# Output-projection schedule for the odd layers: step assignment, the test for running ahead of the value products, and the matching TensorE and VectorE order

A Trainium2 kernel in raw Bass, reviewed for correctness before it was run.

## The reference

~~~python
import numpy as np
import jax
import jax.numpy as jnp
def _softmax(x, axis=-1):
    return jax.nn.softmax(x, axis=axis)
def _gelu(x):
    return jax.nn.gelu(x, approximate=True)
def _silu(x):
    return jax.nn.silu(x)
def _sigmoid(x):
    return jax.nn.sigmoid(x)
def _layernorm(x, axis=-1, eps=1e-05):
    m = jnp.mean(x, axis=axis, keepdims=True)
    v = jnp.var(x, axis=axis, keepdims=True)
    return (x - m) / jnp.sqrt(v + eps)
def _scatter_add(tgt, idx, src, axis=0):
    return tgt.at[idx].add(src)
def _segment_sum(src, seg, n):
    return jax.ops.segment_sum(src, seg, n)
kernel_name = 'mk_xattn_seq_d4_seqx_r2_bda3bf'
def setup_inputs(seed: int=0):
    np.random.seed(seed)
    _w = jnp.asarray
    def _rec_inputs():
        import jax
        import jax.numpy as jnp
        _rk = jax.random.key(seed)
        x = -0.000125 + 0.9999 * jax.random.normal(jax.random.fold_in(_rk, 1), (8, 512, 512), jnp.float32)
        _lenS = 512 - jax.random.randint(jax.random.fold_in(_rk, 7), (8,), 0, max(1, 512 // 4) + 1, jnp.int32)
        _lenS2 = 77 - jax.random.randint(jax.random.fold_in(_rk, 8), (8,), 0, max(1, 77 // 4) + 1, jnp.int32)
        _ctx_2048P = jax.random.normal(jax.random.fold_in(_rk, 11), (8, 16, 1024), jnp.float32)
        _ctx_2048c = jax.random.dirichlet(jax.random.fold_in(_rk, 511), 0.3 * jnp.ones((16,), jnp.float32), (8, 77))
        _ctx_2048t = jnp.einsum('bsk,bkd->bsd', _ctx_2048c, _ctx_2048P)
        _ctx_2048t = _ctx_2048t * jax.lax.rsqrt(jnp.mean(jnp.square(_ctx_2048t)) + 1e-12) * 0.953939
        ctx_2048 = 5.36139e-06 + 1.00015 * (_ctx_2048t + 0.3 * jax.random.normal(jax.random.fold_in(_rk, 611), (8, 77, 1024), jnp.float32))
        _validS = jnp.arange(512)[None, :] < _lenS[:, None]
        _validS2 = jnp.arange(77)[None, :] < _lenS2[:, None]
        _causal = jnp.tril(jnp.ones((512, 512), dtype=bool))
        mask_S_fk1 = jnp.where(_validS[0], 1.0, 0.0).astype(jnp.float32)
        mask_S_fk0 = jnp.where(_validS[0], 0.0, 1.0).astype(jnp.float32)
        return (x, ctx_2048, mask_S_fk1, mask_S_fk0)
    x, ctx_2048, mask_S_fk1, mask_S_fk0 = _rec_inputs()
    def _L0_xattn_setup():
        import jax, jax.numpy as jnp
        import numpy as np
        HEADS = 16
        HEAD_DIM = 64
        SUPPRESS = 20.0
        key = jax.random.key(seed)
        ks = jax.random.split(key, 8)
        B, HW, C, T, CT = (8, 2048, 512, 77, 1024)
        inner = HEADS * HEAD_DIM
        scale = 0.02
        return {'hidden_states': jax.random.normal(ks[0], (B, HW, C), jnp.float32), 'encoder_hidden_states': jax.random.normal(ks[1], (B, T, CT), jnp.float32), 'mask_A': (jax.random.uniform(ks[2], (HW,)) > 0.5).astype(jnp.float32), 'mask_B': (jax.random.uniform(ks[3], (HW,)) > 0.5).astype(jnp.float32), 'Wq': jax.random.normal(ks[4], (C, inner), jnp.float32) * scale, 'Wk': jax.random.normal(ks[5], (CT, inner), jnp.float32) * scale, 'Wv': jax.random.normal(ks[6], (CT, inner), jnp.float32) * scale, 'Wo': jax.random.normal(ks[7], (inner, C), jnp.float32) * scale, 'bo': jnp.zeros((C,), jnp.float32), 'token_indices_A': jnp.array([2, 3], dtype=jnp.int64), 'token_indices_B': jnp.array([5, 6], dtype=jnp.int64)}
    _L0_xattn_all = _L0_xattn_setup()
    _L0_xattn_in = {k: v for k, v in _L0_xattn_all.items() if k in ('Wq', 'Wk', 'Wv', 'Wo', 'bo', 'token_indices_A', 'token_indices_B')}
    del _L0_xattn_all
    def _L1_xattn_setup():
        import jax, jax.numpy as jnp
        import numpy as np
        D_MODEL = 512
        N_HEADS = 16
        N_KV_HEADS = 4
        HEAD_DIM = D_MODEL // N_HEADS
        SPEAKER_DIM = 1024
        EPS = 1e-05
        def rmsnorm(x, w, eps=EPS):
            xf = x.astype(jnp.float32)
            inv = jax.lax.rsqrt(jnp.mean(xf * xf, axis=-1, keepdims=True) + eps)
            return (xf * inv).astype(x.dtype) * w
        key = jax.random.key(seed)
        ks = jax.random.split(key, 7)
        B, T, S = (4, 1024, 256)
        x = jax.random.normal(ks[0], (B, T, D_MODEL), dtype=jnp.float32)
        cond = jax.random.normal(ks[1], (B, S, SPEAKER_DIM), dtype=jnp.float32)
        sq = 0.02
        wq = jax.random.normal(ks[2], (D_MODEL, N_HEADS * HEAD_DIM), dtype=jnp.float32) * sq
        wk = jax.random.normal(ks[3], (SPEAKER_DIM, N_KV_HEADS * HEAD_DIM), dtype=jnp.float32) * sq
        wv = jax.random.normal(ks[4], (SPEAKER_DIM, N_KV_HEADS * HEAD_DIM), dtype=jnp.float32) * sq
        wo = jax.random.normal(ks[5], (N_HEADS * HEAD_DIM, D_MODEL), dtype=jnp.float32) * sq
        norm_w = jnp.ones((D_MODEL,), dtype=jnp.float32)
        return {'x': x, 'cond': cond, 'wq': wq, 'wk': wk, 'wv': wv, 'wo': wo, 'norm_w': norm_w}
    _L1_xattn_all = _L1_xattn_setup()
    _L1_xattn_in = {k: v for k, v in _L1_xattn_all.items() if k in ('wq', 'wk', 'wv', 'wo', 'norm_w')}
    del _L1_xattn_all
    def _L2_xattn_setup():
        import jax, jax.numpy as jnp
        import numpy as np
        HEADS = 16
        HEAD_DIM = 64
        SUPPRESS = 20.0
        key = jax.random.key(seed)
        ks = jax.random.split(key, 8)
        B, HW, C, T, CT = (8, 2048, 512, 77, 1024)
        inner = HEADS * HEAD_DIM
        scale = 0.02
        return {'hidden_states': jax.random.normal(ks[0], (B, HW, C), jnp.float32), 'encoder_hidden_states': jax.random.normal(ks[1], (B, T, CT), jnp.float32), 'mask_A': (jax.random.uniform(ks[2], (HW,)) > 0.5).astype(jnp.float32), 'mask_B': (jax.random.uniform(ks[3], (HW,)) > 0.5).astype(jnp.float32), 'Wq': jax.random.normal(ks[4], (C, inner), jnp.float32) * scale, 'Wk': jax.random.normal(ks[5], (CT, inner), jnp.float32) * scale, 'Wv': jax.random.normal(ks[6], (CT, inner), jnp.float32) * scale, 'Wo': jax.random.normal(ks[7], (inner, C), jnp.float32) * scale, 'bo': jnp.zeros((C,), jnp.float32), 'token_indices_A': jnp.array([2, 3], dtype=jnp.int64), 'token_indices_B': jnp.array([5, 6], dtype=jnp.int64)}
    _L2_xattn_all = _L2_xattn_setup()
    _L2_xattn_in = {k: v for k, v in _L2_xattn_all.items() if k in ('Wq', 'Wk', 'Wv', 'Wo', 'bo', 'token_indices_A', 'token_indices_B')}
    del _L2_xattn_all
    def _L3_xattn_setup():
        import jax, jax.numpy as jnp
        import numpy as np
        D_MODEL = 512
        N_HEADS = 16
        N_KV_HEADS = 4
        HEAD_DIM = D_MODEL // N_HEADS
        SPEAKER_DIM = 1024
        EPS = 1e-05
        def rmsnorm(x, w, eps=EPS):
            xf = x.astype(jnp.float32)
            inv = jax.lax.rsqrt(jnp.mean(xf * xf, axis=-1, keepdims=True) + eps)
            return (xf * inv).astype(x.dtype) * w
        key = jax.random.key(seed)
        ks = jax.random.split(key, 7)
        B, T, S = (4, 1024, 256)
        x = jax.random.normal(ks[0], (B, T, D_MODEL), dtype=jnp.float32)
        cond = jax.random.normal(ks[1], (B, S, SPEAKER_DIM), dtype=jnp.float32)
        sq = 0.02
        wq = jax.random.normal(ks[2], (D_MODEL, N_HEADS * HEAD_DIM), dtype=jnp.float32) * sq
        wk = jax.random.normal(ks[3], (SPEAKER_DIM, N_KV_HEADS * HEAD_DIM), dtype=jnp.float32) * sq
        wv = jax.random.normal(ks[4], (SPEAKER_DIM, N_KV_HEADS * HEAD_DIM), dtype=jnp.float32) * sq
        wo = jax.random.normal(ks[5], (N_HEADS * HEAD_DIM, D_MODEL), dtype=jnp.float32) * sq
        norm_w = jnp.ones((D_MODEL,), dtype=jnp.float32)
        return {'x': x, 'cond': cond, 'wq': wq, 'wk': wk, 'wv': wv, 'wo': wo, 'norm_w': norm_w}
    _L3_xattn_all = _L3_xattn_setup()
    _L3_xattn_in = {k: v for k, v in _L3_xattn_all.items() if k in ('wq', 'wk', 'wv', 'wo', 'norm_w')}
    del _L3_xattn_all
    return {'x': x, 'ctx_2048': ctx_2048, 'mask_S_fk1': mask_S_fk1, 'mask_S_fk0': mask_S_fk0, 'L0_xattn_Wq': _L0_xattn_in['Wq'], 'L0_xattn_Wk': _L0_xattn_in['Wk'], 'L0_xattn_Wv': _L0_xattn_in['Wv'], 'L0_xattn_Wo': _L0_xattn_in['Wo'], 'L0_xattn_bo': _L0_xattn_in['bo'], 'L0_xattn_token_indices_A': _L0_xattn_in['token_indices_A'], 'L0_xattn_token_indices_B': _L0_xattn_in['token_indices_B'], 'L1_xattn_wq': _L1_xattn_in['wq'], 'L1_xattn_wk': _L1_xattn_in['wk'], 'L1_xattn_wv': _L1_xattn_in['wv'], 'L1_xattn_wo': _L1_xattn_in['wo'], 'L1_xattn_norm_w': _L1_xattn_in['norm_w'], 'L2_xattn_Wq': _L2_xattn_in['Wq'], 'L2_xattn_Wk': _L2_xattn_in['Wk'], 'L2_xattn_Wv': _L2_xattn_in['Wv'], 'L2_xattn_Wo': _L2_xattn_in['Wo'], 'L2_xattn_bo': _L2_xattn_in['bo'], 'L2_xattn_token_indices_A': _L2_xattn_in['token_indices_A'], 'L2_xattn_token_indices_B': _L2_xattn_in['token_indices_B'], 'L3_xattn_wq': _L3_xattn_in['wq'], 'L3_xattn_wk': _L3_xattn_in['wk'], 'L3_xattn_wv': _L3_xattn_in['wv'], 'L3_xattn_wo': _L3_xattn_in['wo'], 'L3_xattn_norm_w': _L3_xattn_in['norm_w']}
def reference(x, ctx_2048, mask_S_fk1, mask_S_fk0, L0_xattn_Wq, L0_xattn_Wk, L0_xattn_Wv, L0_xattn_Wo, L0_xattn_bo, L0_xattn_token_indices_A, L0_xattn_token_indices_B, L1_xattn_wq, L1_xattn_wk, L1_xattn_wv, L1_xattn_wo, L1_xattn_norm_w, L2_xattn_Wq, L2_xattn_Wk, L2_xattn_Wv, L2_xattn_Wo, L2_xattn_bo, L2_xattn_token_indices_A, L2_xattn_token_indices_B, L3_xattn_wq, L3_xattn_wk, L3_xattn_wv, L3_xattn_wo, L3_xattn_norm_w):
    import jax
    import jax.numpy as jnp
    def _L0_xattn_ref(hidden_states, encoder_hidden_states, mask_A, mask_B, Wq, Wk, Wv, Wo, bo, token_indices_A, token_indices_B):
        import jax, jax.numpy as jnp
        import numpy as np
        HEADS = 16
        HEAD_DIM = 64
        SUPPRESS = 20.0
        B, HW, C = hidden_states.shape
        T = encoder_hidden_states.shape[1]
        residual = hidden_states
        q = hidden_states @ Wq
        k = encoder_hidden_states @ Wk
        v = encoder_hidden_states @ Wv
        q = q.reshape(B, HW, HEADS, HEAD_DIM).transpose(0, 2, 1, 3)
        k = k.reshape(B, T, HEADS, HEAD_DIM).transpose(0, 2, 1, 3)
        v = v.reshape(B, T, HEADS, HEAD_DIM).transpose(0, 2, 1, 3)
        scale = HEAD_DIM ** (-0.5)
        logits = jnp.einsum('bhqd,bhkd->bhqk', q, k) * scale
        suppress_A_in = 1.0 - mask_A
        suppress_B_in = 1.0 - mask_B
        col_bias = jnp.zeros((HW, T), logits.dtype)
        col_bias = col_bias.at[:, token_indices_A].set((-SUPPRESS * suppress_A_in)[:, None])
        col_bias = col_bias.at[:, token_indices_B].set((-SUPPRESS * suppress_B_in)[:, None])
        logits = logits + col_bias[None, None, :, :]
        probs = jax.nn.softmax(logits, axis=-1)
        out = jnp.einsum('bhqk,bhkd->bhqd', probs, v)
        out = out.transpose(0, 2, 1, 3).reshape(B, HW, HEADS * HEAD_DIM)
        out = out @ Wo + bo
        out = out + residual
        return out
    def _L1_xattn_ref(x, cond, wq, wk, wv, wo, norm_w):
        import jax, jax.numpy as jnp
        import numpy as np
        D_MODEL = 512
        N_HEADS = 16
        N_KV_HEADS = 4
        HEAD_DIM = D_MODEL // N_HEADS
        SPEAKER_DIM = 1024
        EPS = 1e-05
        def rmsnorm(x, w, eps=EPS):
            xf = x.astype(jnp.float32)
            inv = jax.lax.rsqrt(jnp.mean(xf * xf, axis=-1, keepdims=True) + eps)
            return (xf * inv).astype(x.dtype) * w
        B, T, _ = x.shape
        S = cond.shape[1]
        n_rep = N_HEADS // N_KV_HEADS
        residual = x
        xn = rmsnorm(x, norm_w)
        q = (xn @ wq).reshape(B, T, N_HEADS, HEAD_DIM)
        k = (cond @ wk).reshape(B, S, N_KV_HEADS, HEAD_DIM)
        v = (cond @ wv).reshape(B, S, N_KV_HEADS, HEAD_DIM)
        qg = q.reshape(B, T, N_KV_HEADS, n_rep, HEAD_DIM)
        scale = 1.0 / np.sqrt(HEAD_DIM).astype(np.float32)
        scores = jnp.einsum('btgrd,bsgd->bgrts', qg, k) * scale
        attn = jax.nn.softmax(scores.astype(jnp.float32), axis=-1).astype(q.dtype)
        out = jnp.einsum('bgrts,bsgd->btgrd', attn, v).reshape(B, T, N_HEADS * HEAD_DIM)
        return residual + out @ wo
    def _L2_xattn_ref(hidden_states, encoder_hidden_states, mask_A, mask_B, Wq, Wk, Wv, Wo, bo, token_indices_A, token_indices_B):
        import jax, jax.numpy as jnp
        import numpy as np
        HEADS = 16
        HEAD_DIM = 64
        SUPPRESS = 20.0
        B, HW, C = hidden_states.shape
        T = encoder_hidden_states.shape[1]
        residual = hidden_states
        q = hidden_states @ Wq
        k = encoder_hidden_states @ Wk
        v = encoder_hidden_states @ Wv
        q = q.reshape(B, HW, HEADS, HEAD_DIM).transpose(0, 2, 1, 3)
        k = k.reshape(B, T, HEADS, HEAD_DIM).transpose(0, 2, 1, 3)
        v = v.reshape(B, T, HEADS, HEAD_DIM).transpose(0, 2, 1, 3)
        scale = HEAD_DIM ** (-0.5)
        logits = jnp.einsum('bhqd,bhkd->bhqk', q, k) * scale
        suppress_A_in = 1.0 - mask_A
        suppress_B_in = 1.0 - mask_B
        col_bias = jnp.zeros((HW, T), logits.dtype)
        col_bias = col_bias.at[:, token_indices_A].set((-SUPPRESS * suppress_A_in)[:, None])
        col_bias = col_bias.at[:, token_indices_B].set((-SUPPRESS * suppress_B_in)[:, None])
        logits = logits + col_bias[None, None, :, :]
        probs = jax.nn.softmax(logits, axis=-1)
        out = jnp.einsum('bhqk,bhkd->bhqd', probs, v)
        out = out.transpose(0, 2, 1, 3).reshape(B, HW, HEADS * HEAD_DIM)
        out = out @ Wo + bo
        out = out + residual
        return out
    def _L3_xattn_ref(x, cond, wq, wk, wv, wo, norm_w):
        import jax, jax.numpy as jnp
        import numpy as np
        D_MODEL = 512
        N_HEADS = 16
        N_KV_HEADS = 4
        HEAD_DIM = D_MODEL // N_HEADS
        SPEAKER_DIM = 1024
        EPS = 1e-05
        def rmsnorm(x, w, eps=EPS):
            xf = x.astype(jnp.float32)
            inv = jax.lax.rsqrt(jnp.mean(xf * xf, axis=-1, keepdims=True) + eps)
            return (xf * inv).astype(x.dtype) * w
        B, T, _ = x.shape
        S = cond.shape[1]
        n_rep = N_HEADS // N_KV_HEADS
        residual = x
        xn = rmsnorm(x, norm_w)
        q = (xn @ wq).reshape(B, T, N_HEADS, HEAD_DIM)
        k = (cond @ wk).reshape(B, S, N_KV_HEADS, HEAD_DIM)
        v = (cond @ wv).reshape(B, S, N_KV_HEADS, HEAD_DIM)
        qg = q.reshape(B, T, N_KV_HEADS, n_rep, HEAD_DIM)
        scale = 1.0 / np.sqrt(HEAD_DIM).astype(np.float32)
        scores = jnp.einsum('btgrd,bsgd->bgrts', qg, k) * scale
        attn = jax.nn.softmax(scores.astype(jnp.float32), axis=-1).astype(q.dtype)
        out = jnp.einsum('bgrts,bsgd->btgrd', attn, v).reshape(B, T, N_HEADS * HEAD_DIM)
        return residual + out @ wo
    x = _L0_xattn_ref(x, ctx_2048, mask_S_fk1, mask_S_fk0, L0_xattn_Wq, L0_xattn_Wk, L0_xattn_Wv, L0_xattn_Wo, L0_xattn_bo, L0_xattn_token_indices_A, L0_xattn_token_indices_B)
    x = _L1_xattn_ref(x, ctx_2048, L1_xattn_wq, L1_xattn_wk, L1_xattn_wv, L1_xattn_wo, L1_xattn_norm_w)
    x = _L2_xattn_ref(x, ctx_2048, mask_S_fk1, mask_S_fk0, L2_xattn_Wq, L2_xattn_Wk, L2_xattn_Wv, L2_xattn_Wo, L2_xattn_bo, L2_xattn_token_indices_A, L2_xattn_token_indices_B)
    x = _L3_xattn_ref(x, ctx_2048, L3_xattn_wq, L3_xattn_wk, L3_xattn_wv, L3_xattn_wo, L3_xattn_norm_w)
    return x
_drawn_inputs = setup_inputs
def setup_inputs(seed=0):
    import zlib
    import numpy as np
    out = dict(_drawn_inputs(seed))
    spreads = {'L0_xattn_bo': (0.0, 0.1),
     'L1_xattn_norm_w': (1.0, 0.6),
     'L2_xattn_bo': (0.0, 0.1),
     'L3_xattn_norm_w': (1.0, 0.6)}
    factors = {'mask_S_fk1': 8.0,
     'mask_S_fk0': 8.0,
     'L0_xattn_Wq': 2.781,
     'L0_xattn_Wk': 2.748,
     'L1_xattn_wq': 3.772,
     'L1_xattn_wk': 3.719,
     'L2_xattn_Wq': 2.685,
     'L3_xattn_wq': 3.782,
     'L3_xattn_wk': 3.756}
    for name, (base, spread) in spreads.items():
        noise = np.random.default_rng([zlib.crc32(name.encode()), seed]).standard_normal(out[name].shape)
        drawn = base * np.exp(spread * noise) if base else spread * noise
        out[name] = jnp.asarray(drawn.astype(out[name].dtype))
    for name, factor in factors.items():
        out[name] = (out[name] * factor).astype(out[name].dtype)
    return out
~~~

## The kernel before

This version passed the check below.

Parts that the change does not touch are left out, as marked.

~~~python
from collections import namedtuple
from contextlib import ExitStack
import concourse.bass as bass
from concourse import mybir
F32 = mybir.dt.float32
F32R = mybir.dt.float32r
I32 = mybir.dt.int32
ALU = mybir.AluOpType
ACT = mybir.ActivationFunctionType
AX_X = mybir.AxisListType.X
P = 128
B, TOK, D = 8, 512, 512
CTX, CW = 77, 1024
ROWS = B * CTX
KC = CW // P
XC = D // P
PAIRS = 2
GROUPS, GH = 4, 4
TILES = TOK // P
SC = GH * CTX
PART = 2048
BLK = 256
HALF = ROWS // 2
SUPPRESS, EPS = 20.0, 1e-5
VROWS = [min(P, ROWS - P * r) for r in range(-(-ROWS // P))]
class Kind:
    def __init__(self, name, heads_wide, kv_blocks, pieces, out_chunks):
        self.name = name
        self.Q = heads_wide
        self.blocks = kv_blocks
        self.pieces = pieces
        self.O = out_chunks
        self.DH = 128 * heads_wide // GH
        self.key_dmas = 2 if name == "A" else GH
TWICE = 2
REST_A, REST_B = 32, 64
PAIR = 2 * CTX
def value_pieces(outs):
    blocks, pieces = [], []
    if outs == 2:
        for m in range(2):
            first, rest = len(blocks), len(blocks) + 1
            blocks += [(m, m), (TWICE, m)]
            row = P - (PAIR - REST_A)
            pieces += [(2 * m, 0, CTX, first, 0, (0, 2)), (2 * m + 1, 0, P - CTX, first, CTX, (0, 2))]
            pieces += [(2 * m + 1, P - CTX, CTX, rest, REST_A * slot + row, parts)
                       for slot, parts in enumerate(((0, 1), (1, 2), (0, 1)))]
        return blocks, pieces
    blocks = [(0, 0), (1, 0), (TWICE, 0)]
    for n in range(2):
        for h in range(GH):
            lo, hi = max(h * CTX, n * P), min((h + 1) * CTX, n * P + P)
            if lo < hi:
                pieces.append((h, lo - h * CTX, hi - h * CTX, n, lo - n * P, (0, 2)))
    row, t0 = 2 * P - (SC - REST_B), 2 * P - (GH - 1) * CTX
    pieces += [(GH - 1, t0, CTX, TWICE, row, (0, 2)), (GH - 1, t0, CTX, TWICE, 64 + row, (0, 1))]
    return blocks, pieces
KIND_A = Kind("A", 2, *value_pieces(2), 8)
KIND_B = Kind("B", 1, *value_pieces(1), 4)
RING = 3
UNITS = B * GROUPS
NU = 4 * UNITS
BATCHES = 4 * B
STEPS = NU + 2
SPLIT_AT = ((0, 1), (2, 3), (), ())
SQUARE_AT = ((0, 1), (2,), (3,), ())
QUARTER = PART // 4
WEIGHTS = [("woA0", 0, 2, (0, 0, 1, 1)), ("woA1", 0, 3, (2, 2, 3, 3)),
           ("wqB", 0, 0, (29, 29, 30, 30)), ("woB", 0, 1, (32, 33, 34, 35)),
           ("wqA0", 1, 2, (36, 37, 38, 39)), ("wqA1", 1, 3, (40, 41, 42, 43)),
           ("woA0", 1, 0, (63, 64, 65, 65)), ("woA1", 1, 1, (67, 67, 68, 68)),
           ("wqB", 1, 2, (93, 93, 94, 94)), ("woB", 1, 3, (96, 97, 98, 99))]
PIECES = [(name, p, part, c, at[c]) for name, p, part, at in WEIGHTS for c in range(4)]
def kind(u):
    return KIND_B if u // UNITS % 2 else KIND_A
def part_of_queries(layer):
    return (0, 0, 2, 2)[layer]
def part_of_outputs(layer):
    return (2, 1, 0, 3)[layer]
class Plan:
    def __init__(self):
        queries = [("q", 0, m) for m in range(kind(0).Q)]
        acc = []
        for s in range(STEPS):
            if s + 1 < NU:
                queries += [("q", s + 1, m) for m in range(kind(s + 1).Q)]
            if self.stats_at(s) is not None:
                queries.append(("stats", self.stats_at(s)))
            projections = [("proj", gb, m) for gb, m in self.projections(s)]
            if self.ahead(s):
                acc += projections
            if 0 <= s - 2 < NU:
                acc += [("pv", s - 2, m) for m in range(kind(s - 2).Q)]
            if not self.ahead(s):
                acc += projections
        self.q = {item: n for n, item in enumerate(queries)}
        self.acc = {item: n for n, item in enumerate(acc)}
        self.q_splits = {item: n for n, item in enumerate(i for i in queries if i[0] == "q")}
        self.o_splits = {item: n for n, item in enumerate(i for i in acc if i[0] == "pv")}
    def late(self, s):
        found = self.projections(s) if s >= 0 else []
        return found[-1:] if s < NU and kind(s).name == "B" and not self.ahead(s) else []
    def ahead(self, s):
        return 2 * GROUPS <= s < NU and s % (2 * UNITS) == UNITS + 2
    def early(self, s):
        return s < 2 or s + 1 < NU and kind(s + 1) is not kind(s)
    def projections(self, s):
        found = []
        for gb in range(max(0, s // GROUPS - 3), min(BATCHES - 1, s // GROUPS + 1)):
            layer, b = divmod(gb, B)
            for m in range(XC):
                at = GROUPS * gb + 5
                if layer % 2 and b < B - 1:
                    at += m
                elif layer == 1:
                    at += m // 2
                elif layer % 2 == 0 and b == B - 1:
                    at += m // 2
                if at == s:
                    found.append((gb, m))
        return found
    def gathered(self, u):
        return u - UNITS * (u // (2 * UNITS)) + 1
    def rest_later(self, u):
        return kind(u).name == "A" and u + 2 < NU and kind(u + 2).name == "A"
    def biased(self, u, t):
        return TILES * (u - UNITS * (u // (2 * UNITS))) + t + 1
    def stats_at(self, s):
        gb = (s + 1) // GROUPS
        return gb if (s + 1) % GROUPS == 0 and gb < BATCHES and gb // B % 2 else None
    def split(self, s):
        gb = s // GROUPS + 1
        return [(gb, k) for k in SPLIT_AT[s % GROUPS]] if 1 <= gb < BATCHES else []
    def squared(self, s):
        gb = s // GROUPS + 1
        return [(gb, k) for k in SQUARE_AT[s % GROUPS]] if 1 <= gb < BATCHES else []
    def pieces(self, s):
        return [n for n, piece in enumerate(PIECES) if piece[4] == s]
    def b_batch(self, gb):
        return gb % B + B * (gb // (2 * B))
    def batch_before(self, gb):
        return gb - 1 if gb % B else gb - B - 1
    def square_count(self, gb, k):
        return XC * self.b_batch(gb) + k + 1
    def sums_before(self, gb, k):
        return (XC - 1) * self.b_batch(gb) + max(k - 1, 0)
    def keys_count(self, u):
        return 16 * sum(kind(v).key_dmas for v in range(u % 2, u + 1, 2))
    def vals_count(self, u):
        return 16 * sum(len(kind(v).pieces) for v in range(u % 2, u + 1, 2))
    def keys_zeroed(self, u):
        return 2 * (u // UNITS) + u % 2 + 1 if u % UNITS < 2 else 0
    def vals_zeroed(self, u):
        return 2 * (u // UNITS) + u % 2 + 1 if u % UNITS < 2 else 0
    def weights_ready(self, what, layer):
        names = {"q": ("wqA1", "wqB"), "o": ("woA1", "woB")}[what]
        found = [n for n, piece in enumerate(PIECES) if piece[1] == layer // 2 and piece[0] == names[layer % 2]]
        return found[-1] + 1 if found else 0
    def scaled_before(self, n):
        return sum(piece[0] == "wqB" for piece in PIECES[:n + 1])
    def part_free(self, n):
        def queried(u):
            return "q", self.q[("q", u, kind(u).Q - 1)] + 1
        def projected(layer):
            return "acc", self.acc[("proj", B * layer + B - 1, XC - 1)] + 1
        i, c = divmod(n, 4)
        if i < 2 or c:
            return None
        return {2: queried(UNITS - 3), 3: queried(UNITS - 1), 4: projected(0), 5: projected(0),
                6: queried(2 * UNITS - 1), 7: projected(1), 8: queried(3 * UNITS - 3), 9: queried(3 * UNITS - 1)}[i]
def three_passes(pe, out, weights, moving, start, stop):
    pe.matmul(out, weights[0], moving[0], start=start, stop=False)
    pe.matmul(out, weights[0], moving[1], start=False, stop=False)
    return pe.matmul(out, weights[1], moving[0], start=False, stop=stop)
class Lasting:
    def __init__(self, nc, ctx):
        def sb(name, shape, dt):
            return ctx.enter_context(nc.sbuf_tensor(name, shape, dt))
        self.w_s = sb("w_s", [P, 4, 2, PART], F32R)
        self.x_s = sb("x_s", [P, 2, 2, XC, TOK], F32R)
        self.ident = sb("ident", [P, P], F32)
        self.mean_w = sb("mean_w", [P, 1], F32)
        self.mhalf = sb("mhalf", [P, TILES], F32)
        self.bias_s = sb("bias_s", [P, PAIRS, TILES, CTX], F32)
        self.bo = sb("bo", [P, PAIRS, XC], F32)
        self.nw = sb("nw", [P, PAIRS, XC], F32)
Context = namedtuple("Context", "sync scalar vector gpsimd tensor late_lo k_lo all_drained k_stored v_stored chain chain_end "
                                "all_keys all_vals wide_keys wide_vals")
def context_part(nc, ctx, lasting, ctxT, kvw, k_scr, v_scr, k1_scr, v1_scr, x_in, wqA, boA, normB, masks, tokens,
                  token_words):
    NJ = PAIRS * GROUPS + 1
    assert NJ == B + 1
    early = ExitStack()
    def sb(name, shape, dt):
        return early.enter_context(nc.sbuf_tensor(name, shape, dt))
    def sem(name):
        return ctx.enter_context(nc.semaphore(name))
# ... lines 198 to 200 left out
    k_out = sb("k_out", [P, 2, 2, ROWS], F32R)
    v_out = sb("v_out", [P, len(VROWS), 2, BLK], F32R)
    banks = [early.enter_context(nc.psum_tensor(f"ctx_bank{i}", [P, 512], F32)) for i in range(8)]
    w_A, x_s, ident, mean_w, mhalf = lasting.w_s, lasting.x_s, lasting.ident, lasting.mean_w, lasting.mhalf
# ... lines 205 to 223 left out
    NV = len(VROWS)
    FULL = sum(r == P for r in VROWS)
# ... lines 226 to 444 left out
def whole_block(nc, lasting, context_args, x_in, stream, k_scr, v_scr, k1_scr, v1_scr, wqA, woA, wqB, woB):
    with ExitStack() as ctx:
        def sb(name, shape, dt):
            return ctx.enter_context(nc.sbuf_tensor(name, shape, dt))
        def sem(name):
            return ctx.enter_context(nc.semaphore(name))
# ... lines 451 to 471 left out
        def bank(name):
            return ctx.enter_context(nc.psum_tensor(name, [P, 512], F32))
# ... lines 474 to 506 left out
        def _(sp):
# ... lines 508 to 521 left out
            def load_keys(u):
                g, slot, b, p = u % GROUPS, u % 2, u // GROUPS % B, u // (2 * UNITS)
                if u >= 2:
                    sp.wait_ge(s_mm, TILES * (u - 2) + TILES)
# ... lines 526 to 537 left out
            def load_vals(u):
                g, slot, b, p, w = u % GROUPS, u % 2, u // GROUPS % B, u // (2 * UNITS), kind(u).DH
                if u >= 2:
                    sp.wait_ge(acc_mm, plan.acc[("pv", u - 2, kind(u - 2).Q - 1)] + 1)
# ... lines 542 to 577 left out
            for s in range(STEPS):
# ... lines 579 to 581 left out
                if s and kind(s - 1).name == "B":
                    for n in plan.pieces(s - 1):
                        if n + 2 < len(PIECES):
                            load_weights(n + 2)
                for gb, k in plan.squared(s - 1):
# ... lines 587 to 591 left out
                for gb, m in plan.late(s - 1):
                    store(gb, m)
                for gb, m in plan.late(s - 2) + [i for i in plan.projections(s - 1) if i not in plan.late(s - 1)]:
                    if gb + 1 < BATCHES:
                        load_back(gb + 1, m)
                if 2 <= s < NU:
                    load_vals(s)
                if s < NU and kind(s).name == "A":
                    for n in plan.pieces(s):
                        if n + 2 < len(PIECES):
                            load_weights(n + 2)
                for gb, m in plan.projections(s):
                    if (gb, m) not in plan.late(s):
                        store(gb, m)
            for m in range(XC):
# ... lines 607 to 611 left out
        def _(pe):
# ... lines 613 to 643 left out
            def queries(u):
                gb, base = u // GROUPS, part_of_queries(u // UNITS)
                if u % UNITS == 0:
                    after(pe, w_lo, plan.weights_ready("q", u // UNITS))
                for m in range(kind(u).Q):
                    item = plan.q[("q", u, m)]
# ... lines 650 to 707 left out
            def project(gb, m):
                u = GROUPS * gb
                last, base = u + GROUPS - 1, part_of_outputs(u // UNITS)
                item = plan.acc[("proj", gb, m)]
                after(pe, acc_out, item - 1)
                if gb % B == 0 and m == 0:
                    pe.wait_ge(w_lo, plan.weights_ready("o", u // UNITS))
                Q = kind(u).Q
                for k in range(kind(u).O):
                    if m == 0 and k >= kind(u).O - Q:
                        pe.wait_ge(acc_out, plan.acc[("pv", last, k - (kind(u).O - Q))] + 1)
                    w = [w_s[:, base + k // 4, h, 512 * (k % 4) + m * P:512 * (k % 4) + m * P + P] for h in range(2)]
                    mm = three_passes(pe, acc_bank[item % 2][:, :], w,
                                      [o_s[:, h, o_chunk(u + k // Q, k % Q)] for h in range(2)],
                                      k == 0, k == kind(u).O - 1)
                mm.then_inc(acc_mm, 1)
            def finish(ks):
                u = NU - GROUPS
                base = part_of_outputs(3)
                for k in ks:
                    pe.wait_ge(acc_out, plan.acc[("pv", u + k, 0)] + 1)
                    for m in range(XC):
                        if k == 0:
                            if m < 2:
                                pe.wait_ge(q_out, len(plan.q))
                            else:
                                pe.wait_ge(s_sub, TILES * NU)
                        w = [w_s[:, base, h, 512 * k + m * P:512 * k + m * P + P] for h in range(2)]
                        mm = three_passes(pe, ends[m][:, :], w, [o_s[:, h, o_chunk(u + k, 0)] for h in range(2)],
                                          k == 0, k == XC - 1)
                        if k == XC - 1:
                            mm.then_inc(end_mm, 1)
            def stats(gb):
                item = plan.q[("stats", gb)]
                out = q_bank[item % 2]
                after(pe, q_out, item - 1)
                pe.wait_ge(x_power_sem, plan.sums_before(gb, XC))
                for t in range(TILES):
                    mm = pe.matmul(out[:, t:t + 1], x_power[:, t * P:t * P + P], mean_w[:, :],
                                   start=t == 0, stop=t == TILES - 1, skip_group_check=True)
                mm.then_inc(q_mm, 1)
            def run(work, n):
                for _ in range(n):
                    next(work, None)
            def beside(small, large, n):
                for i in range(6):
                    next(small, None)
                    run(large, n * (i + 1) // 6 - n * i // 6)
            context.tensor(pe)
            pe.wait_ge(context.k_lo, context.all_drained)
            pe.wait_ge(context.late_lo, 3)
            for i in range(2):
                mm = pe.matmul(s_bank[i][:, 0:SC], x_s[:, 0, 0, 0, 0:P], x_s[:, 0, 0, 0, 0:SC], start=True, stop=True)
                mm.then_inc(s_opened, 1)
            run(queries(0), 24)
            for s in range(STEPS):
                q = queries(s + 1) if s + 1 < NU else iter(())
                v = values(s - 2) if 0 <= s - 2 < NU else iter(())
                a = s < NU and kind(s).name == "A"
                def turned(n):
                    if 0 <= s - 1 < NU:
                        turn(s - 1, n)
                if a and s < 2:
                    for t in range(TILES):
                        beside(scores(s, t), q, 6)
                        if t >= 2:
                            turned(t - 2)
                    turned(2)
                elif a:
                    half = 12 if kind(s + 1).name == "A" else 6
                    beside(scores(s, 0), q, half)
                    beside(scores(s, 1), q, half)
                    beside(scores(s, 2), v, 4)
                    turned(0)
                    beside(scores(s, 3), v, 4)
                    turned(1)
                    turned(2)
                    for gb, m in plan.projections(s):
                        project(gb, m)
                    if plan.stats_at(s) is not None:
                        stats(plan.stats_at(s))
                elif s < NU:
                    half = 12 if s + 1 < NU and kind(s + 1).name == "A" else 6
                    run(scores(s, 0), 1)
                    run(scores(s, 1), 1)
                    run(q, half)
                    run(scores(s, 2), 1)
                    run(scores(s, 3), 1)
                    if plan.ahead(s):
                        for gb, m in plan.projections(s):
                            project(gb, m)
                    run(v, 3)
                    turned(0)
                    run(q, half)
                    run(v, 9)
                    turned(1)
                    if plan.stats_at(s) is not None:
                        stats(plan.stats_at(s))
                    turned(2)
                    if not plan.ahead(s):
                        for gb, m in plan.projections(s):
                            project(gb, m)
                elif s == NU:
                    run(v, 9)
                    for gb, m in plan.projections(s):
                        project(gb, m)
                    finish((0, 1))
                    turned(0)
                    turned(1)
                    turned(2)
                    finish((2,))
                else:
                    run(v, 9)
                    finish((3,))
        @block.scalar
        def _(act):
            def split_x(gb, k):
                n = front(gb, k)
                act.wait_ge(front_loaded[n % RING], 16 * (n // RING + 1))
                if gb >= 2:
                    act.wait_ge(q_mm, plan.q[("q", GROUPS * gb - 5, kind(GROUPS * gb - 5).Q - 1)] + 1)
                act.activation(x_s[:, gb % 2, 0, k], x_front[:, n % RING], ACT.Copy).then_inc(x_hi, 1)
            def square_x(gb, k):
                n = front(gb, k)
                act.wait_ge(front_loaded[n % RING], 16 * (n // RING + 1))
                if k == 0:
                    if plan.b_batch(gb) >= 1:
                        act.wait_ge(q_mm, plan.q[("stats", plan.batch_before(gb))] + 1)
                    act.activation(x_power[:, :], x_front[:, n % RING], ACT.Square).then_inc(x_sq, 1)
                else:
                    after(act, x_power_sem, plan.sums_before(gb, k))
                    act.activation(xsq[:, :], x_front[:, n % RING], ACT.Square).then_inc(x_sq, 1)
            def bias(u, t):
                if u >= NU or kind(u).name == "B":
                    return
                if u == 0 and t < 2:
                    act.wait_ge(s_opened, t + 1)
                after(act, s_sub, TILES * u + t - 1)
                act.activation(s_bank[t % 2][:, 0:SC].rearrange("q (h n) -> q h n", h=GH),
                               bias_s[:, u // (2 * UNITS), t].unsqueeze(1).broadcast_to([P, GH, CTX]), ACT.Copy)\
                    .then_inc(s_biased, 1)
            def exps(u, half):
                if kind(u).name == "A":
                    act.wait_ge(s_sub, TILES * u + 2 * half + 2)
                    act.activation(prob[:, u % 2, 2 * half:2 * half + 2], prob[:, u % 2, 2 * half:2 * half + 2],
                                   ACT.Exp, scale=float(KIND_A.DH) ** -0.5).then_inc(p_exp, 1)
                    return
                gb = u // GROUPS
                if half == 0:
                    act.wait_ge(rstd_ready, plan.b_batch(gb) + 1)
                for t in range(2 * half, 2 * half + 2):
                    act.wait_ge(s_sub, TILES * u + t + 1)
                    e = act.activation(prob[:, u % 2, t], prob[:, u % 2, t], ACT.Exp, scale=rstd[:, gb % 2, t:t + 1])
                e.then_inc(p_exp, 1)
            def split_q(u):
                for m in range(kind(u).Q):
                    item = plan.q[("q", u, m)]
                    act.wait_ge(q_mm, item + 1)
                    if m == 0 and u >= 2:
                        act.wait_ge(s_mm, TILES * (u - 2) + TILES)
                    act.activation(q_s[:, u % 2, 0, m], q_bank[item % 2][:, :], ACT.Copy).then_inc(q_hi, 1)
                    yield
            def split_t(u, n):
                if u == 0 and n == 0:
                    act.wait_ge(context.v_stored, context.all_vals)
                act.wait_ge(t_mm, 3 * u + n + 1)
                if n == TWICE and kind(u).name == "A":
                    for m in range(2):
                        e = act.activation(pT_s[0:64, 2 * n + m], t_bank[(3 * u + n) % 2][64 * m:64 * m + 64, :],
                                           ACT.Copy)
                    e.then_inc(t_hi, 1)
                    return
                rows = 64 if n == TWICE else P
                act.activation(pT_s[0:rows, 2 * n], t_bank[(3 * u + n) % 2][0:rows, :], ACT.Copy).then_inc(t_hi, 1)
# ... lines 882 to 899 left out
            for s in range(STEPS):
# ... lines 901 to 914 left out
                if s < NU and kind(s).name == "A":
                    if not plan.early(s):
                        next(q, None)
                    bias(s, 2)
# ... lines 919 to 950 left out
        def _(dve):
# ... lines 952 to 973 left out
                        e = dve.tensor_tensor(pT_s[64:64 + REST_A, 2 * n + m],
                                              t_bank[(3 * u + n) % 2][64 * m:64 * m + REST_A, :],
                                              pT_s[0:REST_A, 2 * n + m].bitcast(F32), ALU.subtract)
                    e.then_inc(t_lo, 1)
                elif n == TWICE:
                    dve.tensor_tensor(pT_s[64:P, 2 * n], t_bank[(3 * u + n) % 2][0:64, :],
                                      pT_s[0:64, 2 * n].bitcast(F32), ALU.subtract).then_inc(t_lo, 1)
                else:
                    dve.tensor_tensor(pT_s[:, 2 * n + 1], t_bank[(3 * u + n) % 2][:, :], pT_s[:, 2 * n].bitcast(F32),
                                      ALU.subtract).then_inc(t_lo, 1)
            def rest_o(u, m):
                item, c = plan.acc[("pv", u, m)], o_chunk(u, m)
                dve.wait_ge(o_hi, plan.o_splits[("pv", u, m)] + 1)
                dve.tensor_tensor(o_s[:, 1, c], acc_bank[item % 2][:, :], o_s[:, 0, c].bitcast(F32), ALU.subtract)\
                   .then_inc(acc_out, 1)
            def denominators(u):
                slot = u % 2
                dve.wait_ge(p_exp, 2 * u + 2)
                dve.tensor_reduce(sums[:, slot], prob[:, slot].rearrange("q t (h n) -> q (t h) n", h=GH),
                                  AX_X, ALU.add).then_inc(p_sum, 1)
                dve.wait_ge(p_sum, u + 1)
                dve.reciprocal(rinv[:, slot], sums[:, slot]).then_inc(p_inv, 1)
            def mean_squares(gb):
                item = plan.q[("stats", gb)]
                dve.wait_ge(q_mm, item + 1)
                dve.tensor_scalar(ms[:, gb % 2], q_bank[item % 2][:, 0:TILES], EPS * KIND_B.DH, None, ALU.add)\
                   .then_inc(q_out, 1)
            def add_result(gb, m):
                item, p = plan.acc[("proj", gb, m)], gb // (2 * B)
                dve.wait_ge(acc_mm, item + 1)
                dve.wait_ge(back_loaded[m], 16 * (gb + 1))
                out, here = acc_bank[item % 2][:, :], x_back[:, m]
                if kind(GROUPS * gb).name == "A":
                    dve.scalar_tensor_tensor(out=here, in0=out, scalar=bo[:, p, m:m + 1], in1=here,
                                             op0=ALU.add, op1=ALU.add).then_inc(acc_out, 1)
                else:
                    dve.tensor_tensor(here, out, here, ALU.add).then_inc(acc_out, 1)
            context.vector(dve)
            for _ in rest_q(0):
                pass
            dve.wait_ge(context.k_stored, context.all_keys)
            for s in range(STEPS):
                q = rest_q(s + 1) if s + 1 < NU else iter(())
                pv = kind(s - 2).Q if 0 <= s - 2 < NU else 0
                def turned(n):
                    if 0 <= s - 1 < NU:
                        rest_t(s - 1, n)
                if s < NU and kind(s).name == "A":
                    tile_scores(s, 0)
                    if s >= 2 and plan.rest_later(s - 2):
                        rest_t(s - 2, TWICE)
                    for gb, m in plan.late(s - 1):
                        add_result(gb, m)
                    if not plan.early(s):
                        next(q, None)
                    tile_scores(s, 1)
                    next(q, None)
                    tile_scores(s, 2)
                    if pv == 2:
                        rest_o(s - 2, 0)
                    turned(0)
                    tile_scores(s, 3)
                    turned(1)
                    if pv:
                        rest_o(s - 2, pv - 1)
                    next(q, None)
                    denominators(s)
                    if s >= 1 and not plan.rest_later(s - 1):
                        rest_t(s - 1, TWICE)
                    for gb, m in plan.projections(s):
                        add_result(gb, m)
                    if plan.stats_at(s) is not None:
                        mean_squares(plan.stats_at(s))
                else:
                    if s < NU:
                        for t in range(TILES):
                            tile_scores(s, t)
                    for gb, m in plan.late(s - 1):
                        add_result(gb, m)
                    if plan.ahead(s):
                        denominators(s)
                        for gb, m in plan.projections(s):
                            add_result(gb, m)
                    turned(0)
                    if s < NU and not plan.ahead(s):
                        denominators(s)
                    next(q, None)
                    next(q, None)
                    for m in range(pv):
                        rest_o(s - 2, m)
                    turned(1)
                    if plan.stats_at(s) is not None:
                        mean_squares(plan.stats_at(s))
                    turned(2)
                    for gb, m in plan.projections(s):
                        if (gb, m) not in plan.late(s) and not plan.ahead(s):
                            add_result(gb, m)
            for m in range(XC):
                dve.wait_ge(end_mm, m + 1)
                dve.wait_ge(back_loaded[m], 16 * BATCHES)
                dve.tensor_tensor(x_back[:, m], ends[m][:, :], x_back[:, m], ALU.add).then_inc(end_out, 1)
        @block.gpsimd
        def _(pool):
            def rest_x(gb, k):
                n = front(gb, k)
                pool.wait_ge(x_hi, n + 1)
                pool.tensor_tensor(x_s[:, gb % 2, 1, k], x_front[:, n % RING], x_s[:, gb % 2, 0, k].bitcast(F32),
                                   ALU.subtract).then_inc(x_lo, 1)
            def add_square(gb, k):
                pool.wait_ge(x_sq, plan.square_count(gb, k))
                after(pool, x_power_sem, plan.sums_before(gb, k))
                pool.tensor_tensor(x_power[:, :], x_power[:, :], xsq[:, :], ALU.add).then_inc(x_power_sem, 1)
            def scale_weights(n):
                _, p, _, c, _ = PIECES[n]
                pool.wait_ge(w_loaded[n % 2], 16 * (n // 2 + 1))
                pool.tensor_scalar(stage[:, n % 2], stage[:, n % 2], nw[:, p, c:c + 1], None, ALU.mult)\
                    .then_inc(w_scaled, 1)
            def rest_weights(n):
                _, _, part, c, _ = PIECES[n]
                here = slice(QUARTER * c, QUARTER * (c + 1))
                pool.wait_ge(w_hi, n + 1)
                pool.tensor_tensor(w_s[:, part, 1, here], stage[:, n % 2], w_s[:, part, 0, here].bitcast(F32),
                                   ALU.subtract).then_inc(w_lo, 1)
            def normalise(u):
                slot = u % 2
                pool.wait_ge(p_inv, u + 1)
                view = prob[:, slot].rearrange("q t (h n) -> q (t h) n", h=GH)
                pool.tensor_tensor(view, view, rinv[:, slot].unsqueeze(2).broadcast_to([P, TILES * GH, CTX]),
                                   ALU.mult).then_inc(p_norm, 1)
                if kind(u).name == "A":
                    pool.wait_ge(p_norm, u + 1)
                    if u % UNITS:
                        pool.wait_ge(t_mm, 3 * u)
                    twice = rest[:, :, :].rearrange("q t (w d n) -> q t w d n", w=2, d=2)
                    ends = prob[:, slot].rearrange("q t (w n) -> q t w n", w=2)[:, :, :, PAIR - REST_A:PAIR]
                    for copy in range(2):
                        ins = pool.tensor_copy(twice[:, :, :, copy], ends)
                    ins.then_inc(p_gathered, 1)
            def root(gb):
                pool.wait_ge(q_out, plan.q[("stats", gb)] + 1)
                pool.tensor_tensor(rstd[:, gb % 2], ms[:, gb % 2], mhalf[:, :], ALU.pow).then_inc(rstd_ready, 1)
            context.gpsimd(pool)
            pool.wait_ge(context.chain, context.chain_end)
            for slot in range(2):
                pool.memset(keys_s[:, slot].bitcast(F32), 0.0).then_inc(keys_zeroed, 1)
            for slot in range(2):
                pool.memset(vals_s[:, slot].bitcast(F32), 0.0).then_inc(vals_zeroed, 1)
            pool.wait_ge(vals_zeroed, 2)
            pool.wait_ge(context.v_stored, context.all_vals)
            pool.memset(pT_s[64 + REST_A:P, 2 * TWICE:2 * TWICE + 2].bitcast(F32), 0.0).then_inc(rest_zeroed, 1)
            pool.wait_ge(rest_zeroed, 1)
            for s in range(STEPS):
                def weights():
                    for n in plan.pieces(s):
                        rest_weights(n)
                a = s < NU and kind(s).name == "A"
                for n in plan.pieces(s):
                    if PIECES[n][0] == "wqB":
                        scale_weights(n)
                if s < NU:
                    if s + 2 < NU and kind(s + 2) is not kind(s):
                        pool.wait_ge(s_mm, TILES * s + TILES)
                        pool.memset(keys_s[:, s % 2].bitcast(F32), 0.0).then_inc(keys_zeroed, 1)
                    if s >= 2 and kind(s) is not kind(s - 2):
                        pool.wait_ge(acc_mm, plan.acc[("pv", s - 2, kind(s - 2).Q - 1)] + 1)
                        pool.memset(vals_s[:, s % 2].bitcast(F32), 0.0).then_inc(vals_zeroed, 1)
# ... lines 1140 to 1144 left out
                for gb, k in plan.squared(s):
                    if k and kind(GROUPS * gb).name == "B":
                        add_square(gb, k)
                if not a:
                    weights()
                if plan.stats_at(s) is not None:
                    root(plan.stats_at(s))
def build(nc, words):
    def dram(name, shape, dt=F32, kind="ExternalInput"):
        return nc.dram_tensor(name, shape, dt, kind=kind).ap()
# ... lines 1155 to 1176 left out
def kernel(**inputs):
    import numpy as np
    import concourse.bacc as bacc
    from concourse.bass_utils import run_bass_kernel_spmd as run
    def arr(name):
        return np.asarray(inputs[name])
# ... lines 1183 to 1194 left out
    A, BB = ("L0", "L2"), ("L1", "L3")
# ... lines 1196 to 1214 left out
    build(nc, words)
    r = run(nc, [{n: np.ascontiguousarray(a) for n, a in maps.items()}], core_ids=[0])
    out = r.results[0]["stream"]
    return np.ascontiguousarray(out.transpose(0, 2, 1, 3).reshape(B, D, TOK).transpose(0, 2, 1))
~~~

## The change

In the grouped-query layers the output projection of a batch is spread one chunk per step. The change starts it one step later, so that every chunk depends only on value products of earlier steps. `ahead` becomes a general test of that condition. On such steps TensorE issues the single projection between the first and last score tiles, where it would otherwise wait, and the next unit's queries run together afterwards. VectorE adds the result before the rest of its step, with denominators kept in their usual place.

~~~diff
--- before.py
+++ after.py
@@ -100,9 +100,10 @@
     def late(self, s):
         found = self.projections(s) if s >= 0 else []
         return found[-1:] if s < NU and kind(s).name == "B" and not self.ahead(s) else []
     def ahead(self, s):
-        return 2 * GROUPS <= s < NU and s % (2 * UNITS) == UNITS + 2
+        found = self.projections(s) if s < NU and kind(s).name == "B" else []
+        return bool(found) and GROUPS * found[-1][0] + GROUPS - 1 < s - 2
     def early(self, s):
         return s < 2 or s + 1 < NU and kind(s + 1) is not kind(s)
     def projections(self, s):
         found = []
@@ -110,9 +111,9 @@
             layer, b = divmod(gb, B)
             for m in range(XC):
                 at = GROUPS * gb + 5
                 if layer % 2 and b < B - 1:
-                    at += m
+                    at += 1 + m
                 elif layer == 1:
                     at += m // 2
                 elif layer % 2 == 0 and b == B - 1:
                     at += m // 2
@@ -789,17 +790,22 @@
                 elif s < NU:
                     half = 12 if s + 1 < NU and kind(s + 1).name == "A" else 6
                     run(scores(s, 0), 1)
                     run(scores(s, 1), 1)
-                    run(q, half)
+                    between = plan.ahead(s) and len(plan.projections(s)) == 1
+                    if between:
+                        for gb, m in plan.projections(s):
+                            project(gb, m)
+                    else:
+                        run(q, half)
                     run(scores(s, 2), 1)
                     run(scores(s, 3), 1)
-                    if plan.ahead(s):
+                    if plan.ahead(s) and not between:
                         for gb, m in plan.projections(s):
                             project(gb, m)
                     run(v, 3)
                     turned(0)
-                    run(q, half)
+                    run(q, 2 * half if between else half)
                     run(v, 9)
                     turned(1)
                     if plan.stats_at(s) is not None:
                         stats(plan.stats_at(s))
@@ -1050,13 +1056,14 @@
                             tile_scores(s, t)
                     for gb, m in plan.late(s - 1):
                         add_result(gb, m)
                     if plan.ahead(s):
-                        denominators(s)
+                        if len(plan.projections(s)) == 2:
+                            denominators(s)
                         for gb, m in plan.projections(s):
                             add_result(gb, m)
                     turned(0)
-                    if s < NU and not plan.ahead(s):
+                    if s < NU and not (plan.ahead(s) and len(plan.projections(s)) == 2):
                         denominators(s)
                     next(q, None)
                     next(q, None)
                     for m in range(pv):
~~~

## The check

The check is the build for the chip, then a run in the instruction-level simulator with its race detector on. The run must end, and the outputs must be finite and agree with the reference within bounds. The ways it can end:

A. it passes
B. a data race: two accesses to the same memory (SBUF, PSUM or DRAM) that nothing orders, a PSUM bank conflict among them
C. a semaphore race: a wait that different increments can meet, or an increment or clear that is not ordered with a wait and can change what the wait sees
D. deadlock or hang: instructions wait on each other for ever, whether the build finds the cycle, the simulator stops, or the run times out
E. NaN or inf turns up in an output or on the way
F. wrong values: finite, but they differ from the reference by more than the check allows
G. a read of memory that was never written or still holds another tile's data, or an access out of bounds
H. the build refuses the kernel: no space, an operand or instruction that the hardware rules do not allow, or a check of the builder such as low-precision accumulation
I. the chip stops the program with an error

## The review, before the run

**Schedule in numbers.** UNITS=32, NU=128, BATCHES=32, STEPS=130, so steps run 0..129. For odd layers with b<7 the chunk (gb, m) now sits at `4*gb+6+m`, formerly `4*gb+5+m`.
- Layer 1: gb=8 is at 38..41, and gb=14 is at 62..65.
- Layer 3: gb=24 is at 102..105, and gb=30 is at 126..129.

**`ahead`.**
- s=34 and s=98 stay true, with two projections each. s=33 and s=97 stay false, because 31<31 and 95<95 fail.
- Every B step from 38 and from 102 that carries one chunk is now ahead, since 4gb+3 < 4gb+4+m.
- `Plan.acc` puts projections before pv on these steps. TensorE projects before `run(v, 3)`, and VectorE calls `add_result` before `rest_o`. The three orders agree.

**acc banks.** `project` waits `after(pe, acc_out, item - 1)`. For the moved chunks, the item two earlier was retired by VectorE in the previous step or before. For m=0 the wait on `pv(last)` refers to step s-1, whose `rest_o` waits on nothing from step s. This is safe.

**Score, query and turn order.**
- The projection between score tiles 1 and 2 delays nothing that it waits for.
- `run(q, 2 * half)` issues all 12 query matmuls, or all 24 at s=63 where the next unit is kind A.
- `denominators(s)` after `turned(0)` is the order that ordinary B steps already used.

**o_s reuse.** `o_chunk` is not shown. The old need for `ahead` at 34 suggests eight chunks. Chunk (gb,3) is read at 4gb+9, and pv(4gb+8) comes at 4gb+10. At the B to A change, (14,3) at 65 precedes pv(64) at 66. The copy out waits on a later `acc_mm` count, so this is ordered.

**x_back.** Step 65 now holds (14,3), (15,0), (15,1). SyncE reloads m=3 for gb=15 at step 66, before its `load_vals(66)`, and `add_result(15, 3)` comes later in that step. Stores stay in (gb, m) order. This is safe.

**Weights.** woB is ready at step 35 and step 99, while its first uses are at 38 and 102. `part_free` still ends at proj(15,3), step 66. This is safe.

**The tail deserves the least trust.** At s=129, `range(max(0, 29), min(31, 33))` includes gb=30, and 4*30+5+1+3 = 129. So `projections(129)` is [(30, 3)]. The old schedule ended at 128.

TensorE's branch for s=128 calls `project`, but its last branch is only:

`else: run(v, 9); finish((3,))`

No instruction is emitted for project(30, 3).

The other users of the plan still expect it:
- `Plan.acc` counts 192 pv items plus 124 projections, 316 in all, with ("proj", 30, 3) last as item 315. TensorE supplies 315 `acc_mm` increments.
- VectorE at s=129 is neither late nor ahead, so it calls `add_result(30, 3)` and executes `dve.wait_ge(acc_mm, item + 1)`, which is `acc_mm >= 316`. That count is never reached.
- VectorE therefore never gets to the final `end_mm` loop.
- SyncE's `store(30, 3)` depends on that result.

There is a second hole of the same kind. SyncE reloads from `plan.projections(s - 1)`, so `load_back(31, 3)` would need step 130, which does not exist. The last `dve.wait_ge(back_loaded[m], 16 * BATCHES)` for m=3 would also hang.

Both are unsatisfiable waits, the first cause of a kernel-level hang listed in the Trainium skill's "Debugging Trainium Hangs". No race or wrong operand shows before that point. The numerics are unchanged, because each accumulation keeps its order.

A 1%, B 2%, C 1%, D 93%, E 0.5%, F 1%, G 0.5%, H 0.5%, I 0.5%.

Forecast: D

## The result

The version deadlocked.

~~~text
DeadlockException: Deadlock detected!
simulate(): machine quiescent with 5 timeline(s) still parked — deadlock:
  core 0 I-26067: parked on SemWait { wait: SyncWait { sync_type: semaphore, id: 171, ant_name: Some("acc_mm"), wait_mode: sem_ge_imm, wait_value: Some(316), wait_reg: None }, receive_overhead_ns: 11 }
  core 0 I-27162: parked on SemWait { wait: SyncWait { sync_type: semaphore, id: 97, ant_name: Some("barrier_Pool_Activation_PE_DVE_SP_release"), wait_mode: sem_ge_imm, wait_value: Some(1), wait_reg: None }, receive_overhead_ns: 4 }
  core 0 I-27164: parked on SemWait { wait: SyncWait { sync_type: semaphore, id: 97, ant_name: Some("barrier_Pool_Activation_PE_DVE_SP_release"), wait_mode: sem_ge_imm, wait_value: Some(1), wait_reg: None }, receive_overhead_ns: 12 }
  core 0 I-27170: parked on SemWait { wait: SyncWait { sync_type: semaphore, id: 96, ant_name: Some("barrier_Pool_Activation_PE_DVE_SP_gather"), wait_mode: sem_ge_imm, wait_value: Some(4), wait_reg: None }, receive_overhead_ns: 8 }
  core 0 I-2816: parked on SemWait { wait: SyncWait { sync_type: semaphore, id: 173, ant_name: Some("acc_out"), wait_mode: sem_ge_imm, wait_value: Some(316), wait_reg: None }, receive_overhead_ns: 0 }
  Core 0: DVE is stuck at I-26067 (EventSemaphore, just before kernel.py:1016): acc_mm (Sem171) is 315 and must be >= 316. Everything found on this core that adds to it has run; PE I-17071 (Matmult, kernel.py:704) is the last in program order.
  Core 0: PL is stuck at I-27170 (EventSemaphore, just after kernel.py:1108): barrier_Pool_Activation_PE_DVE_SP_gather (Sem96) is 2 and must be >= 4. DVE I-27165 (Drain, just after kernel.py:1081) would add 1, but comes 11 instructions after I-26067, where DVE is stuck; 1 more instruction would add to it.
  Core 0: PE is stuck at I-27164 (EventSemaphore, just after kernel.py:175): barrier_Pool_Activation_PE_DVE_SP_release (Sem97) is 0 and must be >= 1. PL I-27171 (EventSemaphore) would add 4, but comes 1 instruction after I-27170, where PL is stuck.
  Core 0: ACT is stuck at I-27162 (EventSemaphore, just after kernel.py:891): barrier_Pool_Activation_PE_DVE_SP_release (Sem97) is 0 and must be >= 1. PL I-27171 (EventSemaphore) would add 4, but comes 1 instruction after I-27170, where PL is stuck.
  Core 0: SP is stuck at I-2816 (DMACopy, kernel.py:560): acc_out (Sem173) is 315 and must be >= 316. DVE I-26068 (TensorTensor, kernel.py:1016) would add 1, but comes 1 instruction after I-26067, where DVE is stuck.
~~~

## The repair

A later version passed the same check. Against the failing version:

~~~diff
--- before.py
+++ after.py
@@ -106,19 +106,19 @@
     def early(self, s):
         return s < 2 or s + 1 < NU and kind(s + 1) is not kind(s)
     def projections(self, s):
         found = []
         for gb in range(max(0, s // GROUPS - 3), min(BATCHES - 1, s // GROUPS + 1)):
             layer, b = divmod(gb, B)
             for m in range(XC):
                 at = GROUPS * gb + 5
                 if layer % 2 and b < B - 1:
-                    at += 1 + m
+                    at += m + (gb < BATCHES - 2)
                 elif layer == 1:
                     at += m // 2
                 elif layer % 2 == 0 and b == B - 1:
                     at += m // 2
                 if at == s:
                     found.append((gb, m))
         return found
     def gathered(self, u):
         return u - UNITS * (u // (2 * UNITS)) + 1
~~~

## Why

**The fault.** The line `at += 1 + m` moves every odd-layer chunk with b<7 one step later. For the last such batch, gb=30, chunk m=3 lands at 4·30+5+1+3 = 129. STEPS is NU+2 = 130, so 129 is the final step. The earlier version put that chunk at 128.

At step 129 `projections` returns [(30, 3)]: `range(max(0, 29), min(31, 33))` includes 30. TensorE issues projections in the branches for A steps from step 2 on, for other steps below NU, and for `elif s == NU`. Step 129 falls into the last branch, which is only `run(v, 9)` and `finish((3,))`. At that step TensorE's loop thus has no code for an item that the plan has counted.

**The arithmetic of the message.** `Plan.acc` holds 192 pv items and 31·4 = 124 projections, 316 in all. At step 129 `ahead` is false because of `s < NU`, so pv(127) is item 314 and ("proj", 30, 3) is item 315. TensorE supplies increments for items 0 to 314, hence `acc_mm (Sem171) is 315 and must be >= 316`. The tool adds that everything found that adds to it has run.

**Order of events, in code order.**
- TensorE at step 129 issues pv(127), then `finish((3,))`, and goes on to the closing barrier.
- VectorE at step 129 runs `rest_o` for unit 127, which brings `acc_out` to 315. It then enters `add_result(30, 3)` and stops at `dve.wait_ge(acc_mm, item + 1)`. No later TensorE instruction can release it.
- SyncE waits at kernel.py:560 for `acc_out` 316. The tool names the addition behind VectorE's wait as the missing increment. The line itself is not printed, but the count fits the store of (30, 3).
- Pool waits at the barrier for 4 with 2 present. TensorE and ScalarE wait for Pool's release.

This is a missing producer, not a cycle. The other four engines are stuck as a consequence.

**The repair.** The one changed line is `at += m + (gb < BATCHES - 2)`. BATCHES-2 is 30, so gb=30 alone loses the extra step and returns to 125..128. All other odd-layer batches with b<7 keep the later start. Chunk (30, 3) is at 128, where the `elif s == NU` branch projects it after that step's value products, as `Plan.acc` orders it.

Step 125 now carries (29, 3) and (30, 0). There `ahead` tests 123 < 123 and is false, so both follow pv(123), the last value product that (30, 0) needs. Steps 126 and 127 carry one chunk each and are ahead.

This cures the fault: the counted matmul is emitted again. It removes no wait; the counts that the waits use are recomputed from the plan.

**Unrelated lines.** The new `ahead` test, the `between` path on TensorE and the moved `denominators` are all still in the passing version. They are not the cause.

**Not settled.** SyncE's `load_back(31, 3)` follows `plan.projections(s - 1)` and would have needed step 130 in the failing version. VectorE never reached the final `back_loaded` wait, and SyncE's closing lines are left out, so a second hang there was not run. The repair puts that reload at step 129. Adding a projection to TensorE's last branch instead is also not run; by the printed loop, the reload would still be missing.

## On a chip

It would hang on a chip too: no instruction ever brings `acc_mm` to 316, so VectorE would wait for ever and SyncE's copy behind it as well. This rests on the code, and on the Trainium skill's "Debugging Trainium Hangs", which lists unsatisfiable semaphore waits among the causes of kernel hangs.

## The review in hindsight

The review was right in cause and letter. The deciding step was to evaluate the new formula for the last batch, "4*30+5+1+3 = 129", and then to look at what each engine does at that step: "TensorE's branch for s=128 calls `project`, but its last branch is only" the value products and `finish`. Counting 192 + 124 items gave the exact wait value, `acc_mm >= 316` against 315, that the tool later printed.

One statement goes further than the evidence. The review says that the last `back_loaded` wait for m=3 "would also hang". That follows from the printed loop alone, while the body of `load_back` and SyncE's closing loop are left out. The run stopped before that wait and confirms nothing about it, so it should have been given as conditional.

## What to carry to other kernels

When a schedule formula moves work later, evaluate it for the last item and compare the step with the end of the loop. Then check for every engine that the branch taken at that step emits the work: here VectorE walked the plan generically while TensorE's last step was written by hand. Compare the number of items the plan counts with the increments actually issued, since one counted but never emitted item can leave a wait that nothing meets. Look also at work keyed to the step before, such as a reload from `projections(s - 1)`, which needs one more step after the last item.
